# A change to a kernel

A Trainium2 kernel in Tile. Each change is traced through the code before it is run; then its result is given, and at the end why.

## The inputs

From the reference program:

~~~python
kernel_name = 'mk_conv_preact_d2_conv_nchw64_e1c7c7'
def setup_inputs(seed: int = 0):
    np.random.seed(seed)
    _w = jnp.asarray
    def _rec_inputs():
        import jax
        import jax.numpy as jnp
        _gk = jax.random.key(seed)
        x = -0.0006537 + 1.001 * jax.random.normal(jax.random.fold_in(_gk, 1), (4, 64, 96, 96), jnp.float32)
        return x
    x = _rec_inputs()
    def _L0_conv_setup():
        import jax, jax.numpy as jnp
        import numpy as np
        key = jax.random.key(seed)
        ks = jax.random.split(key, 10)
        B, C, H, W = (4, 64, 96, 96)
        C8 = C // 8
        R = C // 16
        s = 0.05
        return {'x': jax.random.normal(ks[0], (B, C, H, W), dtype=jnp.float32), 'wq': jax.random.normal(ks[1], (C8, C), dtype=jnp.float32) * s, 'bq': jnp.zeros((C8,), dtype=jnp.float32), 'wk': jax.random.normal(ks[2], (C8, C), dtype=jnp.float32) * s, 'bk': jnp.zeros((C8,), dtype=jnp.float32), 'wv': jax.random.normal(ks[3], (C, C), dtype=jnp.float32) * s, 'bv': jnp.zeros((C,), dtype=jnp.float32), 'ca_w1': jax.random.normal(ks[4], (R, C), dtype=jnp.float32) * s, 'ca_w2': jax.random.normal(ks[5], (C, R), dtype=jnp.float32) * s}
    _L0_conv_all = _L0_conv_setup()
    _L0_conv_in = {k: v for k, v in _L0_conv_all.items() if k in ('wq', 'bq', 'wk', 'bk', 'wv', 'bv', 'ca_w1', 'ca_w2', )}
    del _L0_conv_all
    def _L1_conv_setup():
        import jax, jax.numpy as jnp
        import numpy as np
        key = jax.random.key(seed)
        ks = jax.random.split(key, 5)
        B, C_in, C_out, H, W, k = (16, 64, 64, 256, 256, 16)
        scale = 1.0 / (C_in * C_out)
        return {'u': jax.random.normal(ks[0], (B, C_in, H, W), dtype=jnp.float32), 'W_pos_re': scale * jax.random.normal(ks[1], (C_in, C_out, k, k), dtype=jnp.float32), 'W_pos_im': scale * jax.random.normal(ks[2], (C_in, C_out, k, k), dtype=jnp.float32), 'W_neg_re': scale * jax.random.normal(ks[3], (C_in, C_out, k, k), dtype=jnp.float32), 'W_neg_im': scale * jax.random.normal(ks[4], (C_in, C_out, k, k), dtype=jnp.float32)}
    _L1_conv_all = _L1_conv_setup()
    _L1_conv_in = {k: v for k, v in _L1_conv_all.items() if k in ('W_pos_re', 'W_pos_im', 'W_neg_re', 'W_neg_im', )}
    del _L1_conv_all
    return {
        "x": x,
        "L0_conv_wq": _L0_conv_in["wq"],
        "L0_conv_bq": _L0_conv_in["bq"],
        "L0_conv_wk": _L0_conv_in["wk"],
        "L0_conv_bk": _L0_conv_in["bk"],
        "L0_conv_wv": _L0_conv_in["wv"],
        "L0_conv_bv": _L0_conv_in["bv"],
        "L0_conv_ca_w1": _L0_conv_in["ca_w1"],
        "L0_conv_ca_w2": _L0_conv_in["ca_w2"],
        "L1_conv_W_pos_re": _L1_conv_in["W_pos_re"],
        "L1_conv_W_pos_im": _L1_conv_in["W_pos_im"],
        "L1_conv_W_neg_re": _L1_conv_in["W_neg_re"],
        "L1_conv_W_neg_im": _L1_conv_in["W_neg_im"],
    }
~~~

## The kernel

This version passes the check below. Parts that the changes do not touch are left out, as marked.

~~~python
from contextlib import ExitStack
import concourse.bass as bass
import concourse.tile as tile
from concourse import mybir
from concourse._compat import with_exitstack
F32 = mybir.dt.float32
F32R = mybir.dt.float32r
AF = mybir.ActivationFunctionType
ALU = mybir.AluOpType
AX = mybir.AxisListType
PSUM = bass.MemoryType.PSUM
P = 128
B, C, H, W = 4, 64, 96, 96
N = H * W
NPAIR = B // 2
C8 = C // 8
R = C // 16
KW = 16
KH = 32
NB = 512
NBLK = N // NB
NCH = N // P
TILES = 2 * NCH
SIZE, HEAD = 7, 3
DIRECT = 7
AHEAD = 6 * SIZE
ALL = NPAIR * NBLK * TILES
ENGINES = {mybir.EngineType.PE, mybir.EngineType.Activation, mybir.EngineType.DVE}
LAG = 8
SIDE = 4
U = KH * KW * 4
UPAD = 4 * SIDE
STRIP = 8 * W
SQ = 32
NSQ = H // SQ
NSTRIP = N // STRIP
ADDED = (6, 8, 10)
GN_EPS = 1e-5
QK = 4 * C8
FIRST = {"wq": P, "wk": P, "wv": P + QK, "pav": P, "bq": 1, "bk": 1, "low": 2, "nhalf": 1,
         "bv": P, "bqk": QK}
SECOND = {"w1": 2 * R, "w2": P, "ident": P, "fw": 2 * KW, "fh": 4 * KH, "gh": 2 * H, "gw": 4 * W}
PLACE, _at = {}, 0
for _name, _n in {**FIRST, **SECOND}.items():
    PLACE[_name] = slice(_at, _at + _n)
    _at += _n
NCONST = _at
NFIRST = sum(FIRST.values())
NSLOT = 6
NLATE = 3 * NSQ * P
@with_exitstack
def tile_kernel(ctx: ExitStack, tc: tile.TileContext, x, cst, late, spec, out):
# ... lines 53 to 55 left out
    const = ctx.enter_context(tc.tile_pool(name="const", bufs=1))
    xpool = ctx.enter_context(tc.tile_pool(name="xpool", bufs=1))
    small = ctx.enter_context(tc.tile_pool(name="small", bufs=2))
    dram = ctx.enter_context(tc.tile_pool(name="dram", bufs=1, space=bass.MemoryType.DRAM))
    cs = const.tile([P, NCONST], F32, tag="cs", name="cs")
    xs = []
    for p in range(NPAIR):
        xt = xpool.tile([P, N], F32, tag=f"x{p}", name=f"x{p}")
        for s in range(9):
            cols = bass.ts(s, N // 9)
            queue = nc.scalar if p == 0 and s % 2 else nc.sync
            queue.dma_start(xt[:, cols], xf[bass.ts(p, P), cols])
        if p == 0:
# ... lines 69 to 71 left out
    vT = xpool.tile([P, NCH, P], F32, tag="vT", name="vT")
    def named(name, rows=P):
        return cs[:rows, PLACE[name]]
    pav, nhalf, low_sb, ident = named("pav"), named("nhalf"), named("low"), named("ident")
    turn = [0]
    def evacuate(dst, src):
        turn[0] ^= 1
        if turn[0]:
            nc.vector.tensor_copy(dst, src)
        else:
            nc.scalar.copy(dst, src)
    def group_stats(stats, bank, name):
        mv = small.tile([P, 2], F32, tag=f"mv_{name}", name=f"mv_{name}", bufs=1)
        mr = small.tile([P, 2], F32, tag=f"mr_{name}", name=f"mr_{name}")
        t = small.tile([P, 1], F32, tag="t", name=f"t_{name}")
        def first():
            nc.vector.bn_aggr(mv, stats.rearrange("p s k -> p (s k)"))
        def second():
            pm = bank(f"pm_{name}")
            nc.tensor.matmul(pm[:, 0:1], pav, mv[:, 0:1], start=True, stop=True)
            nc.vector.tensor_copy(mr[:, 0:1], pm[:, 0:1])
            d = small.tile([P, 1], F32, tag="d", name=f"d_{name}")
            nc.vector.tensor_tensor(d, mv[:, 0:1], mr[:, 0:1], ALU.subtract)
            nc.vector.scalar_tensor_tensor(t, d, d, mv[:, 1:2], ALU.mult, ALU.add)
        def third():
            pv = bank(f"pv_{name}")
            last = nc.tensor.matmul(pv[:, 0:1], pav, t, start=True, stop=True)
            ve = small.tile([P, 1], F32, tag="ve", name=f"ve_{name}")
            nc.vector.tensor_scalar(ve, pv[:, 0:1], GN_EPS, None, ALU.add)
            nc.gpsimd.tensor_tensor(mr[:, 1:2], ve, nhalf, ALU.pow)
            return last
        return mr, [first, second, third], mv
    def normalize(dst, src, mr):
        nc.vector.tensor_scalar(dst, src, mr[:, 0:1], mr[:, 1:2], ALU.subtract, ALU.mult)
    class Layer1:
        def __init__(self, p, gate, bank, move, queues):
            self.p, self.gate, self.bank, self.move, self.queues = p, gate, bank, move, queues
            self.vd = dram.tile([KH, 32, KW * C], F32, tag=f"vd{p}", name=f"vd_{p}")
            self.vt = None
        def combine(self, s, old):
            cols = bass.ts(s, STRIP)
            nc.vector.scalar_tensor_tensor(xs[self.p][:, cols], xs[self.p][:, cols], self.gate,
                                           old, ALU.mult, ALU.add)
        def spread(self, mr):
            p = self.p
            self.rs = small.tile([P, 3, 2], F32, tag="rs", name=f"rs_{p}")
# ... lines 118 to 124 left out
            m = small.tile([P, 2], F32, tag="m", name=f"m_{p}")
# ... lines 126 to 129 left out
        def constant_mode(self):
            for part in range(2):
                rows = bass.ts(part, C)
                at = self.ut[rows, 2 * part:2 * part + 2]
                nc.vector.tensor_tensor(at, at, self.rs[rows, 2, :], ALU.add)
# ... lines 135 to 176 left out
    class Hidden(Layer1):
        def __init__(self, p, gate, bank, move, work):
            super().__init__(p, gate, bank, move, (nc.sync,) * 3)
            self.work = work
            self.stats = small.tile([P, 2 * NSTRIP, 6], F32, tag="stats1", name=f"stats1_{p}")
            self.olds, self.xts, self.ah = {}, {}, None
            self.xd = dram.tile([NSTRIP, P, STRIP], F32, tag=f"xd{p}", name=f"xd_{p}")
            self.ad = dram.tile([H, 2 * KW, P], F32, tag=f"ad{p}", name=f"ad_{p}")
            self.zd = dram.tile([H, 2 * KW, 2, C], F32, tag=f"zd{p}", name=f"zd_{p}")
        def more_room(self):
            room = self.work.tile([P, 2 * KW * P], F32, tag="ah", name=f"room_{self.p}")
            rooms = [room[:, bass.ts(i, KW * C)] for i in range(4)]
            self.wts = (self.wts + rooms[:3]) * (KH // 8)
            self.place_of_vt = lambda: rooms[3]
        def fetch(self, s):
            p = self.p
            self.olds[s] = self.work.tile([P, STRIP], F32, tag="old", bufs=2, name=f"old_{p}_{s}")
            nc.sync.dma_start(self.olds[s], xf[bass.ts(p, P), bass.ts(s, STRIP)])
        def result(self, s, x1d):
            cols, old = bass.ts(s, STRIP), self.olds[s]
            if s + 1 < NSTRIP:
                self.fetch(s + 1)
            self.combine(s, old)
            nc.sync.dma_start(x1d[:, cols], xs[self.p][:, cols])
            nc.vector.transpose(old, xs[self.p][:, cols])
            nc.sync.dma_start(self.xd[s], old)
            for i in (2 * s, 2 * s + 1):
                nc.vector.bn_stats(self.stats[:, i, :], xs[self.p][:, bass.ts(i, STRIP // 2)])
        def turned(self, s):
            self.xts[s] = self.work.tile([W, STRIP // W * P], F32, tag="xT", bufs=2,
                                         name=f"xT_{self.p}_{s}")
            for n in range(NSQ):
                nc.sync.dma_start(
                    self.xts[s][bass.ts(n, SQ), :].rearrange("w (h k c) -> w h k c", k=4, c=SQ),
                    self.xd[s].rearrange("(k w) (h n c) -> n w h k c", k=4, n=NSQ, c=SQ)[n])
        def stats_steps(self):
            mr, steps, _ = group_stats(self.stats, self.bank, f"l1_{self.p}")
            return steps + [lambda: self.spread(mr)]
        def along_w(self, m):
# ... lines 216 to 220 left out
            ae = self.work.tile([P, NB], F32, tag="ae", bufs=2, name=f"ae_{self.p}_{m}")
            self.move(ae, pa)
            if self.ah is None:
                self.ah = self.work.tile([P, 2 * KW * P], F32, tag="ah", name=f"ah_{self.p}")
# ... lines 225 to 231 left out
        def along_h(self, b):
# ... lines 233 to 245 left out
            t = self.work.tile([P, NB], F32, tag="ae", bufs=2, name=f"t_{self.p}_{b}")
# ... lines 247 to 254 left out
        def weights(self, rows):
            for h in rows:
                nc.sync.dma_start(self.wts[h], spec[h])
        def back_h(self, e, half, b):
            first = e * KW + half * (KW // 2)
            ks, rows = slice(first, first + KW // 2), bass.ts(b, 2 * KH)
            pz = self.bank(f"pz_{self.p}_{b}_{e}_{half}")
            nc.tensor.matmul(pz[:H, :], named("gh")[rows, bass.ts(e, H)],
                             self.vt[rows, bass.ts(half, KW // 2 * C)], start=True, stop=True)
            zt = self.work.tile([P, NB], F32, tag="ae", bufs=2, name=f"zt_{self.p}_{b}_{first}")
            self.move(zt[:H, :], pz[:H, :])
            nc.sync.dma_start(self.zd[:, ks, b, :],
                                     zt[:H, :].rearrange("h (k o) -> h k o", o=C))
            if b == 1:
                for j in range(4):
                    nc.sync.dma_start(
                        self.z[32 * j + first:32 * j + first + KW // 2, :, :],
                        self.zd[j::4, ks, :, :].rearrange("h k b o -> k h (b o)"))
        def back_w(self, i, x1d):
            s = i // 2
            cols = bass.ts(s, STRIP)
            if i % 2 == 0:
                self.old = self.work.tile([P, STRIP], F32, tag="old", bufs=2,
                                          name=f"x1_{self.p}_{s}")
                nc.sync.dma_start(self.old, x1d[:, cols])
            py = self.bank(f"py_{self.p}_{i}")
            for b in range(2):
                nc.tensor.matmul(py[bass.ts(b, C), :4 * W], self.z[:, i, bass.ts(b, C)],
                                 named("gw"), start=True, stop=True)
            o = self.old[:, bass.ts(i % 2, 4 * W)]
            nc.vector.tensor_tensor(o, py[:, :4 * W], o, ALU.add)
            if i % 2:
                nc.sync.dma_start(outf[bass.ts(self.p, P), cols], self.old)
    with tc.tile_pool(name="work", bufs=1) as work, \
            tc.tile_pool(name="kv", bufs=1) as kvp, \
            tc.tile_pool(name="q", bufs=2) as qp, \
            tc.tile_pool(name="att", bufs=1) as attp, \
            tc.tile_pool(name="ps_s", bufs=1, space=PSUM) as ps_s:
        banks = ps_s.tile([P, 8, NB], F32, tag="banks", name="banks")
        spare = [0]
        at = attp.tile([P, 14, NB], F32, tag="at", name="at")
        kT = kvp.tile([P, NBLK, NB // 2], F32R, tag="kT", name="kT")
        split = [dram.tile([NBLK, QK, 3, NB], F32, tag=f"qk{p}", name=f"qk_{p}") for p in range(NPAIR)]
        def bank_a(name):
            return banks[:, spare[0], :]
        def halves(src, bias, name):
            shape = [P, src.shape[-1]]
            u = qp.tile(shape, F32, tag="turned", name=f"full_{name}")
            h = qp.tile(shape, F32R, tag="t", name=f"high_{name}", bufs=1)
            nc.vector.tensor_scalar(u, src, bias, None, ALU.add)
            nc.vector.tensor_copy(h, u)
            return u, h
        projected = [None]
        attended = [None]
        mark = [None]
        def low_or_high(dst, u, h, is_low):
            mark[0] = nc.vector.scalar_tensor_tensor(dst, h.bitcast(F32), is_low, u,
                                                     ALU.mult, ALU.add)
        def later(step):
            with tc.issue_after(mark[0].ins):
                step()
        def keys(p, s):
            pp = bank_a(f"pk_{p}_{s}")
            for e in range(2):
                cols = bass.ts(e, P // 2)
                projected[0] = nc.tensor.matmul(
                    pp[cols, :NB // 2], named("wk")[:, cols],
                    xs[p][:, bass.ts(2 * s + e, NB // 2)], start=True, stop=True)
            ku, kh = halves(pp[:, :NB // 2], named("bk"), f"k_{p}_{s}")
            low_or_high(kT[:, s, :], ku, kh, low_sb[:, 1:2])
        def values_of(p, s, width=P + QK):
            pp = banks[:, spare[0]:spare[0] + 2, :2 * width].rearrange(
                "p h (a m) -> p h a m", a=2)
            src = xs[p][:, bass.ts(s, NB)].rearrange("p (a m h) -> p a h m", a=2, h=2)
            for h in range(2):
                for a in range(2):
                    for e in range(2):
                        projected[0] = nc.tensor.matmul(
                            pp[bass.ts(e, P // 2), h, a, :], src[:, a, h, bass.ts(e, P // 2)],
                            named("wv")[:, :width], start=True, stop=True)
            def values():
                nc.vector.tensor_tensor(
                    vT[:, 4 * s:4 * s + 4, :].rearrange("p (h a) m -> p h a m", h=2),
                    pp[:, :, :, :P],
                    named("bv").unsqueeze(1).unsqueeze(1).to_broadcast([P, 2, 2, P]), ALU.add)
            if width == P:
                return values()
            u = qp.tile([P, 2, 2, QK], F32, tag="u", name=f"u_{p}_{s}", bufs=1)
            t = qp.tile([P, 3, 2, 2, QK], F32R, tag="t", name=f"t_{p}_{s}", bufs=1)
            nc.vector.tensor_tensor(
                u, pp[:, :, :, P:].rearrange("p h a m -> p a h m"),
                named("bqk").unsqueeze(1).unsqueeze(1).to_broadcast([P, 2, 2, QK]), ALU.add)
            values()
            of = u.rearrange("p a h (b t o) -> p t b (a h) o", b=2, t=2)
            pieces = [(of[:, 1, b].unsqueeze(3).to_broadcast([P, 4, C8, 2]),
                       t[:, b].rearrange("p a h (l o y) -> p l (a h) o y", l=2, y=2))
                      for b in range(2)]
            pieces += [(of[:, 0].rearrange("p b k o -> p k b o"),
                        t[:, 2].rearrange("p a h (b o l) -> p l (a h) b o", b=2, l=2))]
            for whole, to in pieces:
                nc.vector.tensor_copy(to[:, 0], whole)
                nc.vector.tensor_tensor(to[:, 1], whole, to[:, 0].bitcast(F32), ALU.subtract)
            turned = qp.tile([P, 3, 2, NB // 8], F32, tag="turned", name=f"turned_{p}_{s}")
            nc.vector.transpose(turned.rearrange("p k a (m h) -> p (k a) h m", h=2),
                                t.rearrange("p k a h m -> p (k a) h m").bitcast(F32))
            for g in range(4):
                nc.sync.dma_start(
                    split[p][s].rearrange("r k (a g m) -> g r (k a) m", a=2, g=4)[g],
                    turned[bass.ts(g, QK)].rearrange("r k a m -> r (k a) m"))
        def known_keys(p, s):
            for r in range(4):
                nc.gpsimd.dma_start(
                    kT[bass.ts(r, QK), s, :].bitcast(F32),
                    split[p][s][:, r % 2, bass.ts(r // 2, NB // 2)])
        def queries(p, n):
            q = qp.tile([P, NB], F32R, tag="q", name=f"q_{p}_{n}")
            for i in range(8):
                nc.sync.dma_start(
                    q[bass.ts(i, QK // 2), :].bitcast(F32),
                    split[p][n][bass.ts(i // 2 % 2, QK // 2), 2, :])
            return q
        def first_queries():
            pq = bank_a("pq_first")
            projected[0] = nc.tensor.matmul(pq, named("wq"), xs[0][:, :NB], start=True, stop=True)
            qu, qh = at[:, 12, :], at[:, 13, :].bitcast(F32R)
            nc.vector.tensor_scalar(qu, pq, named("bq"), None, ALU.add)
            nc.vector.tensor_copy(qh, qu)
            q = qp.tile([P, NB], F32R, tag="q", name="q_first")
            low_or_high(q, qu, qh, low_sb[:, 0:1])
            return q
        def energies(t):
            for i in range(total[t] - sizes[t], total[t]):
                r = 32 * (i % 4)
                nc.tensor.matmul(banks[:, bank_of(i), :],
                                 kT[r:r + 32, i % TILES // 8, :].rearrange(
                                     "r (m h) -> r h m", h=2)[:, i // 4 % 2],
                                 ask[i // TILES][r:r + 32, :], start=True, stop=True)
        def bank_of(i):
            return order[burst[i]][i - total[burst[i]] + sizes[burst[i]]]
        def parts(t):
            head = heads[t]
            for lo, part in ((0, order[t][:head]), (head, order[t][head:])):
                if part:
                    yield 7 * (t % 2) + lo, min(part), len(part)
        def place(i):
            of, bank, _ = next(p for p in parts(burst[i]) if p[1] <= bank_of(i) < p[1] + p[2])
            return of + bank_of(i) - bank
        def sigmoids(t):
            for of, bank, n in parts(t):
                nc.scalar.activation(at[:, of:of + n, :], banks[:, bank:bank + n, :], AF.Sigmoid)
        def values_times(t):
            h = done[t - 1] if t else 0
            while h < done[t]:
                n = 1 if h % 2 or h + 1 == done[t] else 2
                yield h // 2, slice(h % 2 * NB // 2, (h % 2 + n) * NB // 2)
                h += n
        def attend(items):
            for pair, cols in items:
                n, j = divmod(pair, NCH)
                acc = banks[:, 7 - n % 2 * 7, :]
                for b in range(2):
                    half = slice(b * C, (b + 1) * C)
                    attended[0] = nc.tensor.matmul(
                        acc[half, cols], vT[:, j, half], at[:, place(2 * pair + b), cols],
                        start=(j == 0), stop=(j == NCH - 1 and cols.stop == NB))
                if j == NCH - 1 and cols.stop == NB:
                    p, m = divmod(n, NBLK)
                    blk = xs[p][:, bass.ts(m, NB)]
                    nc.vector.scalar_tensor_tensor(blk, acc, 1.0, blk, ALU.mult, ALU.add,
                                                   accum_out=sums[p][:, m:m + 1])
                    mark[0] = nc.vector.tensor_reduce(maxs[p][:, m:m + 1], blk, AX.X, ALU.max)
        def stats_of(p):
            stats = small.tile([P, NBLK, 6], F32, tag="stats", name=f"stats0_{p}")
            mr, steps, mv = group_stats(stats, bank_a, f"l0_{p}")
            each = [lambda s=s: nc.vector.bn_stats(stats[:, s, :], xs[p][:, bass.ts(s, NB)])
                    for s in range(NBLK)]
            norm = [lambda s=s: normalize(xs[p][:, bass.ts(s, NB)], xs[p][:, bass.ts(s, NB)], mr)
                    for s in range(NBLK)]
            return each + steps, norm, mv
        sums = [small.tile([P, NBLK], F32, tag=f"sums{p}", name=f"sums_{p}") for p in range(2)]
        maxs = [small.tile([P, NBLK], F32, tag=f"maxs{p}", name=f"maxs_{p}") for p in range(2)]
        def after(p):
            f = small.tile([P, 2], F32, tag="f", name=f"f_{p}")
            hid = small.tile([2 * R, 2], F32, tag="hid", name=f"hid_{p}")
            gate = small.tile([P, 1], F32, tag="gate", name=f"gate_{p}")
            def means():
                tot = small.tile([P, 1], F32, tag="tot", name=f"tot_{p}")
                nc.vector.tensor_reduce(tot, sums[p], AX.X, ALU.add)
                nc.vector.tensor_scalar(f[:, 0:1], tot, 1.0 / N, None, ALU.mult)
                nc.vector.tensor_reduce(f[:, 1:2], maxs[p], AX.X, ALU.max)
            def hidden():
                ph = bank_a(f"ph_{p}")
                nc.tensor.matmul(ph[:2 * R, 0:2], named("w1"), f, start=True, stop=True)
                nc.vector.tensor_scalar(hid, ph[:2 * R, 0:2], 0.0, None, ALU.max)
            def gates():
                pg = bank_a(f"pg_{p}")
                projected[0] = nc.tensor.matmul(pg[:, 0:2], named("w2", 2 * R), hid,
                                                start=True, stop=True)
                gsum = small.tile([P, 1], F32, tag="gsum", name=f"gsum_{p}")
                nc.vector.tensor_reduce(gsum, pg[:, 0:2], AX.X, ALU.add)
                nc.scalar.activation(gate, gsum, AF.Sigmoid)
            return gate, [means, hidden, gates], f
        def warm(s, n=NB):
            return nc.tensor.matmul(banks[:, 7, :n], xs[0][:, s * NB:s * NB + P], xs[0][:, s * NB:s * NB + n],
                                    start=True, stop=True)
        each, norm0, _ = stats_of(0)
        for s, step in enumerate(each):
            last = step()
            if s < NBLK:
                warm(s, NB // 2)
        with tc.issue_after(last.ins):
            warm(NBLK - 3)
        def warm_behind():
            with tc.issue_after(projected[0].ins):
                warm(NBLK - 1, NB // 2)
        norm0[0]()
        norm0[1]()
        spare[0] = 2
        keys(0, 0)
        warm_behind()
        spare[0] = 3
        q = first_queries()
        warm_behind()
        spare[0] = 0
        values_of(0, 0, P)
        warm_behind()
        together, alone, ends = {}, {}, {}
        def end(t, step):
            ends.setdefault(t, []).append(step)
        chain, ready, started = [], [0], [0]
        def follow(own, step, wait=1, since=0):
            chain.append((own, step, wait, since))
        early = []
        def fetch():
            held = xpool.tile([P, N], F32, tag="x0", name="w_early")
            early.extend(held[:, bass.ts(i, KW * C)] for i in range(9))
            for i, w in enumerate(early):
                nc.gpsimd.dma_start(w, spec[NSLOT + i])
        def second_layer(first):
            gate, steps, _ = after(0)
            end(first + 1, steps[0])
            for step in steps[1:]:
                follow(True, step, 2)
            l1 = Hidden(0, gate, bank_a, lambda dst, src: nc.vector.tensor_copy(dst, src), work)
            x1d = dram.tile([P, N], F32, tag="x1", name="x1d")
            end(first + 3, lambda: l1.fetch(0))
            for s in range(NSTRIP):
                end(first + 7 + 6 * s, lambda s=s: l1.result(s, x1d))
                end(first + 9 + 6 * s, lambda s=s: l1.turned(s))
            for m in range(H // 16):
                follow(True, lambda m=m: l1.along_w(m), 1, 22 + 12 * m)
            stats = l1.stats_steps()
            follow(None, stats[0])
            for step in stats[1:]:
                follow(True, step, 2)
            def workspace():
                ws = xpool.tile([P, N], F32, tag="x0", name="ws")
                l1.ut = ws[:, :U + UPAD]
                rows = [ws[:, U + UPAD + KW * C * i:U + UPAD + KW * C * (i + 1)]
                        for i in range(6)]
                l1.wts = rows[:5]
                l1.vms = [rows[5]] * (KH // 4)
                l1.z = ws[:, U + UPAD:U + UPAD + 3072].rearrange("q (h m) -> q h m", m=P)
                l1.weights(range(5))
            def more_room():
                l1.more_room()
                l1.weights(range(5, 8))
                l1.constant_mode()
            def mixing(q, half):
                l1.mix(q, half)
                if half and q + 2 < KH // 4:
                    l1.weights(range(4 * q + 8, 4 * q + 12))
            follow(None, workspace)
            for b in range(2):
                follow(True, lambda b=b: l1.along_h(b), 2)
            follow(None, more_room)
            for q in range(KH // 4):
                for half in range(2):
                    follow(True, lambda q=q, half=half: mixing(q, half), 2)
            for i in range(8):
                follow(True, lambda i=i: l1.back_h(i // 4, i // 2 % 2, i % 2), 2 if i else 7)
            for i in range(H // 4):
                follow(False, lambda i=i: l1.back_w(i, x1d), 2 if i else 9)
            follow(None, fetch, 30)
        each, norm1, mv1 = stats_of(1)
        again = vT.rearrange("p j m -> p (j m)")
        kept = [TILES * (NPAIR * NBLK - 1) + 2 * (STRIP // P) * (s + 1) for s in range(NSTRIP)]
        ask, asked, known, valued, normal, renewed, again_at = {0: q}, 1, 2, 2, 3, 0, 0
        heads = [HEAD]
        sizes, total, order, done, block, edges = [5], [5], [list(range(2, 7))], [], [], set()
        way = 1
        together[-1] = [None]
        while len(done) < len(sizes):
            t, was = len(done), done[-1] if done else 0
            n = max(1, -(-was // TILES))
            edge = TILES * n
            crossing = edge < min(ALL, total[t] - 1)
            block.append(n if crossing else n - 1)
            if crossing:
                edges.add(t)
                for i in range(4):
                    if n >= 10 and 4 * (n - 10) + i < NBLK:
                        end(t + 2 + i, norm1[4 * (n - 10) + i])
                    if 4 * (n - 1) + i <= NBLK:
                        end(t + 2 + i, each[4 * (n - 1) + i])
                if n in (6, 7):
                    alone[t + 3] = each[NBLK + n - 5]
                if n == NBLK:
                    second_layer(t)
                    ready[0] = started[0] = t
            elif total[t] < ALL:
                steps = together.setdefault(t, [])
                if known < DIRECT and known <= (total[t] + 2 * SIZE - 1) // 8:
                    steps.append((1, lambda s=known: keys(0, s)))
                    known += 1
                while (valued < min(NBLK, (total[t] + 4 * SIZE - 1) // 8 + 1)
                       and sum(n for n, _ in steps) <= 2):
                    steps.append((2, lambda s=valued: values_of(0, s)))
                    if valued >= DIRECT:
                        end(t, lambda s=valued: known_keys(0, s))
                    valued += 1
                while normal < min(NBLK, valued + 2):
                    end(t, norm0[normal])
                    normal += 1
                if renewed < NBLK and was >= TILES * (NBLK - 1) + 8 * (renewed + 1):
                    steps.append((2, lambda s=renewed: values_of(1, s)))
                    end(t, lambda s=renewed: known_keys(1, s))
                    renewed += 1
                if asked < NPAIR * NBLK and total[t] + AHEAD >= TILES * asked:
                    end(t, lambda n=asked: ask.update({n: queries(n // NBLK, n % NBLK)}))
                    asked += 1
                while chain and not steps and t not in alone:
                    own, step, wait, since = chain[0]
                    if t < max(ready[0] + wait, started[0] + since):
                        break
                    if own:
                        alone[t] = step
                    elif own is None:
                        end(t, step)
                    else:
                        steps.append((1, step))
                    ready[0] = t
                    chain.pop(0)
            if total[t] == ALL:
                done.append(ALL)
                break
            few = crossing or t in alone
            free = range(1, 7) if few else range(7) if block[t] % 2 == 0 else range(1, 8)
            if crossing:
                way = 1 if n % 2 else -1
            elif together.get(t - 1):
                way = -way
            heads.append(max(HEAD, sum(size for size, _ in together.get(t, ()))))
            order.append(list(free)[::way][:ALL - total[t]])
            sizes.append(len(order[-1]))
            total.append(total[t] + sizes[-1])
            to = was + sizes[-1]
            if to > total[t] - to % 2:
                to = max(total[-1] - LAG, min(to, total[t] - total[t] % 2))
            done.append(max(edge + 2, to) if crossing else min(edge, to))
            while again_at < NSTRIP and done[t] >= kept[again_at]:
                end(t, lambda s=again_at: nc.sync.dma_start(
                    again[:, bass.ts(s, STRIP)], xf[bass.ts(1, P), bass.ts(s, STRIP)]))
                again_at += 1
        T = len(sizes)
        for s in range(again_at, NSTRIP):
            end(T - 1, lambda s=s: nc.sync.dma_start(
                again[:, bass.ts(s, STRIP)], xf[bass.ts(1, P), bass.ts(s, STRIP)]))
        burst = [t for t, size in enumerate(sizes) for _ in range(size)]
        assert not chain and renewed == NBLK and asked == NPAIR * NBLK
        energies(0)
        sigmoids(0)
        later(norm0[2])
        spare[0] = 7
        keys(0, 1)
        spare[0] = 0
        values_of(0, 1)
        with tc.manual_schedule(engines=ENGINES):
            put_off = []
            for t in range(T):
                if t + 1 < T:
                    energies(t + 1)
                if t in alone:
                    spare[0] = block[t] % 2 * 7
                    alone[t]()
                items = list(values_times(t))
                old = sum(1 for pair, _ in items if t and 2 * pair < total[t - 1])
                attend(items[:old])
                if t + 1 < T:
                    sigmoids(t + 1)
                at_work = next((i for i in range(old, len(items)) if sum(
                    c.stop - c.start for _, c in items[:i]) >= (heads[min(t + 1, T - 1)] + 1) * NB // 2), len(items))
                attend(items[old:at_work])
                i = 0
                for size, step in together.get(t, ()):
                    spare[0] = min(order[t + 1][i:i + size])
                    i += size
                    step()
                attend(items[at_work:])
                put_off += ends.get(t, [])
                if t + 1 not in edges:
                    for step in put_off:
                        step()
                    put_off = []
        spare[0] = 7
        gate, steps, f = after(1)
        with tc.issue_after(attended[0].ins):
            for n in (NB, NB // 2):
                nc.tensor.matmul(banks[:, 3, :n], cs[:, :P], cs[:, :n], start=True, stop=True)
        for step in steps:
            step()
    with tc.tile_pool(name="tail", bufs=1, reuse_waits="tile") as tail, \
            ExitStack() as banks:
        def psum(name, bufs=1):
            return banks.enter_context(
                tc.tile_pool(name=name, bufs=bufs, space=PSUM, reuse_waits="tile"))
        def place_of(tag, name):
            return tail.tile([P, KW * C], F32, tag=tag, name=name)
        def weight(tag, h):
            wts[h] = place_of(tag, f"w_{h}")
            nc.gpsimd.dma_start(wts[h], spec[h])
        wts = {NSLOT + i: w for i, w in enumerate(early)}
        for h in range(NSLOT - 4):
            weight(f"w{h}", h)
        lc = tail.tile([P, NLATE], F32, tag="late", name="lc")
        nc.gpsimd.dma_start(lc, late)
        fw = lc[:, :NSQ * P]
        fh = lc[:, NSQ * P:3 * NSQ * P].rearrange("q (s m) -> q s m", s=2)
        w_mid = tail.tile([P, 4 * KW * C], F32, tag="z", name="w_mid")
        for i in range(4):
            wts[NSLOT - 4 + i] = w_mid[:, bass.ts(i, KW * C)]
            nc.gpsimd.dma_start(wts[NSLOT - 4 + i], spec[NSLOT - 4 + i])
        def occupy(n, behind, pool):
            pd = pool.tile([P, NB], F32, tag="idle", name=f"idle_{behind.ins.name}")
            with tc.issue_after(behind.ins):
                for _ in range(n):
                    nc.tensor.matmul(pd, cs[:, :P], cs[:, :NB], start=True, stop=True)
        small_bank = psum("ps_m")
        l1 = Layer1(1, gate, lambda name: small_bank.tile([P, NB], F32, tag="m", name=name),
                    evacuate, (nc.sync, nc.gpsimd, nc.scalar))
        l1.wts = wts
        occupy(4, projected[0], small_bank)
# ... lines 697 to 699 left out
        less = small.tile([P, 1], F32, tag="less", name="less")
        nc.vector.tensor_scalar(less, mv[:, 0:1], -1.0, None, ALU.mult)
        squares = small.tile([P, NSTRIP], F32, tag="squares", name="squares")
        pa_bank, pu_bank = psum("ps_w"), psum("ps_u")
        pu = [pu_bank.tile([P, NB], F32, tag=f"u{b}", name=f"pu_{b}") for b in range(2)]
# ... lines 705 to 709 left out
        for s in range(NSTRIP):
# ... lines 711 to 718 left out
            if i == 0:
                pa = pa_bank.tile([P, 2 * NB], F32, tag="a", name=f"pa_{n}", bufs=2)
# ... lines 721 to 740 left out
        var = small.tile([P, 1], F32, tag="var", name="var")
# ... lines 742 to 756 left out
        l1.ut = tail.tile([P, U + UPAD], F32, tag="u", name="u_1")
# ... lines 758 to 773 left out
        l1.vms = [tail.tile([P, KW * C], F32, tag="vm", bufs=4, name=f"vm_{q}")
# ... lines 775 to 777 left out
        l1.bank = lambda name: mix_bank.tile([P, NB], F32, tag="v", name=name, bufs=7)
# ... lines 779 to 785 left out
        pz = [[pz_bank.tile([P, NB], F32, tag=f"z{b}{i}", name=f"pz_{b}_{i}") for i in range(4)]
# ... lines 787 to 795 left out
        z = tail.tile([P, P, SQ], F32, tag="z", name="z_1")
# ... lines 797 to 803 left out
        HG = 4
        rows_of = x1.rearrange("q (j g m) -> q g j m", j=NSQ, m=HG * W)
        for g in range(SQ // HG):
            py = py_bank.tile([P, NSQ, NB], F32, tag="y", name=f"py_{g}")
# ... lines 808 to 817 left out
def _constants(l0):
    import numpy as np
    kh = np.r_[0:KH // 2, H - KH // 2:H]
# ... lines 821 to 828 left out
    def put(name, what, rows=slice(0, P)):
        a[rows, PLACE[name]] = what
    for name, w, bias in (("wq", "wq", "bq"), ("wk", "wk", "bk")):
# ... lines 832 to 846 left out
    put("bv", np.tile(l0["bv"], 2)[None, :])
# ... lines 848 to 854 left out
    put("gh", np.tile(np.concatenate(gh, 1), (2, 1)))
# ... lines 856 to 858 left out
    for c, s in ((ch, sh), (sh, -ch)):
        for n in range(NSQ):
            rows = slice(n * SQ, (n + 1) * SQ)
            m = np.concatenate([np.kron(np.eye(2), c[rows]), np.kron(np.eye(2), s[rows])], 1)
            b.append(np.tile(m, (2, 1)))
    return a, np.concatenate(b, 1).astype(np.float32)
def kernel(**inputs):
# ... lines 866 to 881 left out
    for name, a in sent.items():
        arrays[f"in_{name}_dram"] = np.ascontiguousarray(a)
        args.append(nc.dram_tensor(f"in_{name}_dram", a.shape, mybir.dt.from_np(a.dtype),
                                   kind="ExternalInput").ap())
    args.append(nc.dram_tensor("out_0_dram", (B, C, H, W), F32, kind="ExternalOutput").ap())
# ... lines 887 to 891 left out
~~~

## The check

Each version is built for the chip and then run in the instruction-level simulator with its race detector on. The run must end, and the outputs must be finite and agree with the reference within bounds. A version can fail by a data race, a semaphore race, a deadlock, NaN or inf, wrong values, a read of memory that it has not written, or a refusal by the build. The simulator fills memory that was never written with NaN and refuses most reads of bytes that still belong to an earlier tile. Tile gives a tile its slot at its first write; tiles of one tag take their slots in the order in which the code first writes them, while other ready work may be reordered; a deadlock over slots is found when the kernel is built.

## Change 1, to the kernel above

~~~diff
--- before.py
+++ after.py
@@ -21,7 +21,7 @@
 NBLK = N // NB
 NCH = N // P
 TILES = 2 * NCH
-SIZE, HEAD = 7, 3
+SIZE, HEAD = 7, 4
 DIRECT = 7
 AHEAD = 6 * SIZE
 ALL = NPAIR * NBLK * TILES
@@ -293,17 +293,10 @@
         banks = ps_s.tile([P, 8, NB], F32, tag="banks", name="banks")
         spare = [0]
         at = attp.tile([P, 14, NB], F32, tag="at", name="at")
-        kT = kvp.tile([P, NBLK, NB // 2], F32R, tag="kT", name="kT")
+        kT = kvp.tile([P, NBLK, 2, P], F32R, tag="kT", name="kT")
         split = [dram.tile([NBLK, QK, 3, NB], F32, tag=f"qk{p}", name=f"qk_{p}") for p in range(NPAIR)]
         def bank_a(name):
             return banks[:, spare[0], :]
-        def halves(src, bias, name):
-            shape = [P, src.shape[-1]]
-            u = qp.tile(shape, F32, tag="turned", name=f"full_{name}")
-            h = qp.tile(shape, F32R, tag="t", name=f"high_{name}", bufs=1)
-            nc.vector.tensor_scalar(u, src, bias, None, ALU.add)
-            nc.vector.tensor_copy(h, u)
-            return u, h
         projected = [None]
         attended = [None]
         mark = [None]
@@ -320,8 +313,16 @@
                 projected[0] = nc.tensor.matmul(
                     pp[cols, :NB // 2], named("wk")[:, cols],
                     xs[p][:, bass.ts(2 * s + e, NB // 2)], start=True, stop=True)
-            ku, kh = halves(pp[:, :NB // 2], named("bk"), f"k_{p}_{s}")
-            low_or_high(kT[:, s, :], ku, kh, low_sb[:, 1:2])
+            shape = [P, NB // 2]
+            u = qp.tile(shape, F32, tag="turned", name=f"full_k_{p}_{s}")
+            nc.vector.tensor_scalar(u.rearrange("p (h m) -> p m h", h=2),
+                                    pp[:, :NB // 2].rearrange("p (m h) -> p m h", h=2),
+                                    named("bk"), None, ALU.add)
+            def rest():
+                h = qp.tile(shape, F32R, tag="t", name=f"high_k_{p}_{s}", bufs=1)
+                nc.vector.tensor_copy(h, u)
+                low_or_high(kT[:, s, :, :].rearrange("p h m -> p (h m)"), u, h, low_sb[:, 1:2])
+            return rest
         def values_of(p, s, width=P + QK):
             pp = banks[:, spare[0]:spare[0] + 2, :2 * width].rearrange(
                 "p h (a m) -> p h a m", a=2)
@@ -338,34 +339,39 @@
                     pp[:, :, :, :P],
                     named("bv").unsqueeze(1).unsqueeze(1).to_broadcast([P, 2, 2, P]), ALU.add)
             if width == P:
-                return values()
+                values()
+                return None
             u = qp.tile([P, 2, 2, QK], F32, tag="u", name=f"u_{p}_{s}", bufs=1)
-            t = qp.tile([P, 3, 2, 2, QK], F32R, tag="t", name=f"t_{p}_{s}", bufs=1)
             nc.vector.tensor_tensor(
                 u, pp[:, :, :, P:].rearrange("p h a m -> p a h m"),
                 named("bqk").unsqueeze(1).unsqueeze(1).to_broadcast([P, 2, 2, QK]), ALU.add)
             values()
-            of = u.rearrange("p a h (b t o) -> p t b (a h) o", b=2, t=2)
-            pieces = [(of[:, 1, b].unsqueeze(3).to_broadcast([P, 4, C8, 2]),
-                       t[:, b].rearrange("p a h (l o y) -> p l (a h) o y", l=2, y=2))
-                      for b in range(2)]
-            pieces += [(of[:, 0].rearrange("p b k o -> p k b o"),
-                        t[:, 2].rearrange("p a h (b o l) -> p l (a h) b o", b=2, l=2))]
-            for whole, to in pieces:
-                nc.vector.tensor_copy(to[:, 0], whole)
-                nc.vector.tensor_tensor(to[:, 1], whole, to[:, 0].bitcast(F32), ALU.subtract)
-            turned = qp.tile([P, 3, 2, NB // 8], F32, tag="turned", name=f"turned_{p}_{s}")
-            nc.vector.transpose(turned.rearrange("p k a (m h) -> p (k a) h m", h=2),
-                                t.rearrange("p k a h m -> p (k a) h m").bitcast(F32))
-            for g in range(4):
-                nc.sync.dma_start(
-                    split[p][s].rearrange("r k (a g m) -> g r (k a) m", a=2, g=4)[g],
-                    turned[bass.ts(g, QK)].rearrange("r k a m -> r (k a) m"))
+            def rest():
+                t = qp.tile([P, 3, 2, 2, QK], F32R, tag="t", name=f"t_{p}_{s}", bufs=1)
+                of = u.rearrange("p a h (b t o) -> p t b (a h) o", b=2, t=2)
+                pieces = [(of[:, 1, b].unsqueeze(3).to_broadcast([P, 4, C8, 2]),
+                           t[:, b].rearrange("p a h (l o y) -> p l (a h) o y", l=2, y=2))
+                          for b in range(2)]
+                pieces += [(of[:, 0].rearrange("p b k o -> p k b o"),
+                            t[:, 2].rearrange("p a h (b o l) -> p l (a h) b o", b=2, l=2))]
+                for whole, to in pieces:
+                    nc.vector.tensor_copy(to[:, 0], whole)
+                    nc.vector.tensor_tensor(to[:, 1], whole, to[:, 0].bitcast(F32), ALU.subtract)
+                turned = qp.tile([P, 3, 2, NB // 8], F32, tag="turned", name=f"turned_{p}_{s}")
+                nc.vector.transpose(turned.rearrange("p k a (m h) -> p (k a) h m", h=2),
+                                    t.rearrange("p k a h m -> p (k a) h m").bitcast(F32))
+                for g in range(4):
+                    nc.sync.dma_start(
+                        split[p][s].rearrange("r k (a g m) -> g r (k a) m", a=2, g=4)[g],
+                        turned[bass.ts(g, QK)].rearrange("r k a m -> r (k a) m"))
+            return rest
         def known_keys(p, s):
+            come = work.tile([P, STRIP], F32, tag="old", bufs=2, name=f"come_{p}_{s}")[:, :NB // 2]
             for r in range(4):
-                nc.gpsimd.dma_start(
-                    kT[bass.ts(r, QK), s, :].bitcast(F32),
-                    split[p][s][:, r % 2, bass.ts(r // 2, NB // 2)])
+                nc.gpsimd.dma_start(come[bass.ts(r, QK), :],
+                                    split[p][s][:, r % 2, bass.ts(r // 2, NB // 2)])
+            return lambda: nc.vector.tensor_copy(
+                kT[:, s, :, :], come.rearrange("p (m h) -> p h m", h=2))
         def queries(p, n):
             q = qp.tile([P, NB], F32R, tag="q", name=f"q_{p}_{n}")
             for i in range(8):
@@ -386,8 +392,7 @@
             for i in range(total[t] - sizes[t], total[t]):
                 r = 32 * (i % 4)
                 nc.tensor.matmul(banks[:, bank_of(i), :],
-                                 kT[r:r + 32, i % TILES // 8, :].rearrange(
-                                     "r (m h) -> r h m", h=2)[:, i // 4 % 2],
+                                 kT[r:r + 32, i % TILES // 8, i // 4 % 2, :],
                                  ask[i // TILES][r:r + 32, :], start=True, stop=True)
         def bank_of(i):
             return order[burst[i]][i - total[burst[i]] + sizes[burst[i]]]
@@ -470,7 +475,7 @@
         norm0[0]()
         norm0[1]()
         spare[0] = 2
-        keys(0, 0)
+        keys(0, 0)()
         warm_behind()
         spare[0] = 3
         q = first_queries()
@@ -481,6 +486,10 @@
         together, alone, ends = {}, {}, {}
         def end(t, step):
             ends.setdefault(t, []).append(step)
+        def arrive(t, p, s):
+            come = []
+            end(t, lambda: come.append(known_keys(p, s)))
+            end(t + 2, lambda: come[0]())
         chain, ready, started = [], [0], [0]
         def follow(own, step, wait=1, since=0):
             chain.append((own, step, wait, since))
@@ -541,9 +550,20 @@
         kept = [TILES * (NPAIR * NBLK - 1) + 2 * (STRIP // P) * (s + 1) for s in range(NSTRIP)]
         ask, asked, known, valued, normal, renewed, again_at = {0: q}, 1, 2, 2, 3, 0, 0
         heads = [HEAD]
-        sizes, total, order, done, block, edges = [5], [5], [list(range(2, 7))], [], [], set()
+        sizes, total, order, done, block, edges = [5], [5], [[4, 5, 6, 3, 2]], [], [], set()
         way = 1
-        together[-1] = [None]
+        def bank_order(few, odd, n):
+            if way < 0:
+                odd = not odd
+            if few:
+                a = [4, 5, 6, 3, 2, 1]
+            elif not odd:
+                a = [4, 5, 6, 3, 2, 1, 0]
+            elif 0 < n < HEAD:
+                a = [5, 6, 7, 4, 3, 2, 1]
+            else:
+                a = [4, 5, 6, 7, 3, 2, 1]
+            return a if way > 0 else [7 - bank for bank in a]
         while len(done) < len(sizes):
             t, was = len(done), done[-1] if done else 0
             n = max(1, -(-was // TILES))
@@ -567,18 +587,18 @@
                 if known < DIRECT and known <= (total[t] + 2 * SIZE - 1) // 8:
                     steps.append((1, lambda s=known: keys(0, s)))
                     known += 1
-                while (valued < min(NBLK, (total[t] + 4 * SIZE - 1) // 8 + 1)
+                while (valued < min(NBLK, (total[t] + 5 * SIZE - 1) // 8 + 1)
                        and sum(n for n, _ in steps) <= 2):
                     steps.append((2, lambda s=valued: values_of(0, s)))
                     if valued >= DIRECT:
-                        end(t, lambda s=valued: known_keys(0, s))
+                        arrive(t, 0, valued)
                     valued += 1
                 while normal < min(NBLK, valued + 2):
                     end(t, norm0[normal])
                     normal += 1
                 if renewed < NBLK and was >= TILES * (NBLK - 1) + 8 * (renewed + 1):
                     steps.append((2, lambda s=renewed: values_of(1, s)))
-                    end(t, lambda s=renewed: known_keys(1, s))
+                    arrive(t, 1, renewed)
                     renewed += 1
                 if asked < NPAIR * NBLK and total[t] + AHEAD >= TILES * asked:
                     end(t, lambda n=asked: ask.update({n: queries(n // NBLK, n % NBLK)}))
@@ -599,13 +619,11 @@
                 done.append(ALL)
                 break
             few = crossing or t in alone
-            free = range(1, 7) if few else range(7) if block[t] % 2 == 0 else range(1, 8)
-            if crossing:
-                way = 1 if n % 2 else -1
-            elif together.get(t - 1):
+            if together.get(t - 1):
                 way = -way
-            heads.append(max(HEAD, sum(size for size, _ in together.get(t, ()))))
-            order.append(list(free)[::way][:ALL - total[t]])
+            beside = sum(size for size, _ in together.get(t, ()))
+            heads.append(HEAD - 1 if 0 < beside < HEAD else HEAD)
+            order.append(bank_order(few, block[t] % 2, beside)[:ALL - total[t]])
             sizes.append(len(order[-1]))
             total.append(total[t] + sizes[-1])
             to = was + sizes[-1]
@@ -626,9 +644,9 @@
         sigmoids(0)
         later(norm0[2])
         spare[0] = 7
-        keys(0, 1)
+        keys(0, 1)()
         spare[0] = 0
-        values_of(0, 1)
+        values_of(0, 1)()
         with tc.manual_schedule(engines=ENGINES):
             put_off = []
             for t in range(T):
@@ -645,12 +663,16 @@
                 at_work = next((i for i in range(old, len(items)) if sum(
                     c.stop - c.start for _, c in items[:i]) >= (heads[min(t + 1, T - 1)] + 1) * NB // 2), len(items))
                 attend(items[old:at_work])
-                i = 0
+                i, put_by = 0, []
                 for size, step in together.get(t, ()):
+                    if size == 2 and i > 1:
+                        put_by.pop(0)()
                     spare[0] = min(order[t + 1][i:i + size])
                     i += size
+                    put_by += [step() or (lambda: None)]
+                attend(items[at_work:])
+                for step in put_by:
                     step()
-                attend(items[at_work:])
                 put_off += ends.get(t, [])
                 if t + 1 not in edges:
                     for step in put_off:
~~~

### Trace

Step 1. The hunks, in order.
- `HEAD` goes from 3 to 4. It feeds `heads`, `parts`, `place` and `at_work`.
- `kT` becomes `[P, NBLK, 2, P]`, the same bytes. `halves` goes.
- `keys` writes `u` (tag `turned`) in h-major order and returns `rest` (tag `t`, then `kT`).
- `values_of` returns `rest` (tags `t` and `turned`, then the DMAs into `split`), or None at width P.
- `known_keys` fills `come` (pool `work`, tag `old`, 2 slots) by DMA and returns a DVE copy into `kT`.
- `energies` indexes `kT` directly.
- The set-up calls add `()`. `arrive` puts the DMA at end t and the copy at end t+2.
- `bank_order` replaces `free` and `way`, and `together[-1]` goes. The look-ahead of `values_of` is 5*SIZE.
- The main loop collects `put_by`.

Step 2. Is the key layout the same? Formerly key column m*2+h was read through `"r (m h) -> r h m"`. Now `u.rearrange("p (h m) -> p m h", h=2)` receives `pp` viewed as (m h), so u[h*128+m] = pp[2m+h]. It goes flat into `kT[:, s, h, m]`, and `energies` reads `kT[r:r+32, s, i // 4 % 2, :]`, a [32,128] operand. The copy from `come` uses `"p (m h) -> p h m"`, which gives the same layout. The values in `split` were already written as F32R in `t`, so rounding them again on the copy changes nothing. The bytes of `come` that are read are columns 0..255, all filled by the four DMAs of 32 partitions.

Step 3. Is every part of a burst a contiguous run of banks, as `min(part), len(part)` needs?
- Way 1, head 4: [4,5,6,3] is 3..6, the rest 2,1,0. Odd: 4..7, then 3,2,1. Few: 3..6, then 2,1.
- Head 3 (beside 1..3): [4,5,6], then 3..0. Odd: [5,6,7], then 4..1.
- Way -1 mirrors by 7-bank: [3,2,1,4] is 1..4, then 5,6,7; the odd list gives 3..0, then 4..6; [2,1,0], then 3..6.
- Burst 0: [4,5,6,3] and [2] give `at` 0..3 and 4.
A truncated last list is also contiguous in each part. `heads` and `bank_order` test the same 0 < n < 4, so they agree.

Step 4. Does any list hold the accumulator bank? `acc` is bank 7 for an even block and 0 for an odd one. Way 1 even gives 0..6. Way -1 even flips `odd`, and the mirror of 1..7 is 0..6. Odd blocks get 1..7 both ways. A crossing or an `alone` trip gets 1..6, so `spare[0] = block[t] % 2 * 7` is not in the burst.

Step 5. Two-bank steps use `min(order[t+1][i:i+size])` and the next bank. For (1,2): bank 4, then [5,6]; odd 5, then [6,7]; mirrored 3, then [2,1], min 1. For (2,2) on an even list the second slice is [6,3], min 3, so banks 3 and 4 are used, not 6 and 3. Is that a fault? Bank 3 is in the head, already read by `sigmoids(t + 1)`. Bank 4 was written by the first step's matmuls and read by its two DVE adds, which precede in the trace. Both regions lie in the one tile `banks`, so the second step's matmuls wait on those reads. The first step's deferred `rest` reads `u`, not PSUM. Mirrored: [1,4], min 1, banks 1 and 2, also in the head. It costs time but gives the right data.

Step 6. Early schedule by hand, total = 5, 12, 19, 26, 33, 40, 47, 54, 61, 68...
- t=0: keys 2, values 2. t=1: 3 and 3. t=2: 4 and 4. t=3: known 5 > 39//8, so values 5 and 6.
- t=4: keys 5, values 7. t=5: keys 6, values 8. t=6: values 9, 10. t=7: values 11. t=8: none. t=9: values 12. t=10: values 13.
Keys: `rest` runs in iteration t, after `energies(t+1)`, so total[t+1] must be at most 8s. s=2: 12 and 16; s=5: 40 and 40; s=6: 47 and 48. All hold.

Step 7. Does the copy at end t+2 come too late? It follows `energies(t+3)` in the trace, so total[t+3] must be at most 8s. s=7, t=4: 54 and 56. s=8, t=5: 61 and 64. s=9, t=6: 68 and 72. s=11, t=7: 75 and 88. s=12, t=9: 89 and 96. s=13, t=10: 96 and 104. In general a block is first admitted with total[t] at most 8s-28, so total[t+3] is at most 8s-7. The last, s=17, is admitted at t=14, before the first edge at 144, so `put_off` does not delay any.

Step 8. Second image pair: `renewed` needs was at least 2448+8(s+1), and its keys are first read at 2592+8s. A delay of two or three bursts (21 tiles) plus the lag leaves about 100 tiles. Old readers of kT[s] for block 17 stand earlier in the trace, since `was` has passed them.

Step 9. Is x normalised in time, now that values run further ahead? `normal < min(NBLK, valued + 2)` after t=2 (valued 5) gives blocks up to 6, and t=3 takes 5 and 6. After t=5 (valued 9) up to 10, and t=6 takes 9 and 10. t=0 uses block 2, done by `later(norm0[2])`.

Step 10. Deferred tiles. `u` has one slot: in (2,2), `if size == 2 and i > 1: put_by.pop(0)()` runs the first `rest` before the second `u` is written. In (1,2), i is 1, so nothing is popped; the keys' `u` is in tag `turned` with two slots, and its `rest` runs before the values' `rest` takes `t` and `turned`. The `split` DMAs are traced before `put_off`, so `known_keys` reads written DRAM. A `back_w` step returns None and gets the empty lambda. `values_of(0, 0, P)` is not called twice.

Step 11. Slots of `old`. Arrivals at t, t+1, t+2 put the first copy ahead of the third DMA in the list of end t+2, because it was appended earlier. t=4,5,6 has two arrivals at t=6: a further DMA waits for a copy that is later on DVE. That copy needs only its own earlier DMA, and the DMAs are on gpsimd, outside `ENGINES`. So there is no cycle. `l1.fetch(0)` at first+3 may be listed before the copy of `come_1_17` (end first+4). It needs only an earlier slot freed; its consumer `result(0)` is at first+7, after all the copies.

Step 12. Does the new bank order disturb `at` or the accumulation? `sizes` keep 7 and 6, `done[0]` is 4, done[1] is 11, done[2] is 18, with total-1 after that. The slots of burst t-1 are consumed by `items[:old]` before `sigmoids(t+1)`. A crossing still takes edge+2, so both column halves of j=0 go in one `start=True` matmul. By the Trainium skill's account of zero regions, that keeps a second start from clearing the first half's bits. The energies of one burst each have their own bank, and a bank's next write waits for a read of it by another engine.

Step 13. Space and operands: `come` has the shape of the other `old` tiles, and `kT` is unchanged in size. An fp32 PSUM read on DVE is allowed by the Trainium skill's PSUM access table. The chain is paced from the crossing at n == 18, where no step count changed, so `assert not chain and renewed == NBLK` should still hold.

Step 14. Weighing. No fault was found. The riskiest access is the late copy into `kT`, with two tiles to spare at s=7; `(total[t] + 5 * SIZE - 1) // 8 + 1` closes it. Next is the overlap of banks 3 and 4 in (2,2), closed by the earlier DVE reads of the same tile. The forecast is that the version passes, with some doubt left about slot handling of `old` in the builder.

Verdict before the run: it passes the check (chance of passing: 85 in 100).

### Result

The version passed the check.

## Why change 1 passed

A near version deadlocked:

~~~text
DeadlockException: Deadlock detected!
Tile ws_9626 (needed by I-9627, InstDMACopy from kernel.py::257) is waiting for a slot of tag 'x0' of pool 'xpool' (bufs=1); all of that tag's slots are held by x0_67.
Tile u_0_6_427 (needed by I-429, InstTensorTensor from kernel.py::346) is waiting for a slot of tag 'u' of pool 'q' (bufs=1); all of that tag's slots are held by u_0_5_415.
Tile q_0_2_1368 (needed by I-1369, InstDMACopy from kernel.py::378) is waiting for a slot of tag 'q' of pool 'q' (bufs=2); all of that tag's slots are held by q_0_1_966, q_first_178.
If the tiles on a line above must be live at the same time, raise bufs= for their tag or give some of them another tag.
[cut]
~~~

From that version to this one (the hunks that bear on the fault; 5 others are left out):

~~~diff
--- before.py
+++ after.py
@@ -666,11 +666,12 @@
                 i, put_by = 0, []
                 for size, step in together.get(t, ()):
+                    if size == 2 and i > 1:
+                        put_by.pop(0)()
                     spare[0] = min(order[t + 1][i:i + size])
                     i += size
-                    put_by.append(step())
+                    put_by += [step() or (lambda: None)]
                 attend(items[at_work:])
                 for step in put_by:
-                    if step:
-                        step()
+                    step()
                 put_off += ends.get(t, [])
                 if t + 1 not in edges:
~~~

The fragile place is two `values_of` steps in one trip, now that `rest` is deferred. At t=3 `total[t]` is 26, keys 5 are not due (`39 // 8` is 4), and blocks 5 and 6 are both admitted. Tag `u` has `bufs=1`. All reads of `u_0_5` are in its `rest`, so that must be issued before the first write of `u_0_6`. `if size == 2 and i > 1: put_by.pop(0)()` does this: at the second step i is 2.

The near version only appended and ran every `rest` after `attend(items[at_work:])`. A look-ahead of `4 * SIZE`, as before the change, would admit the same two blocks: `53 // 8 + 1` is 7. Its message says `u_0_6_427`, needed by I-429, waits for tag `u`, held by `u_0_5_415`. DVE is in `ENGINES` of `manual_schedule`, so the write of `u_0_6` stood ahead of the reads that free `u_0_5`. The `x0` and `q` lines are likely work stuck behind this.

The deciding rule, one slot freed by its last reader under fixed order, comes from the code and the message. Moving the `tile()` calls of `h` and `t` changes nothing here, since the slot is given at the first write. The look-ahead and `t + 2` do not bear on this deadlock either.

On a chip. No chip run of this version is shown, and a pass in the simulator leaves that open.

The trace in hindsight. The forecast was right. Step 10 decided it: it names the single slot of `u` and the line that runs the first `rest` early. Step 14 nevertheless ranks the late copy into `kT` as riskiest, and the near run shows the slot of `u` was the place that broke.

Step 12 is false in "with total-1 after that": at the first crossing, t=21, `total[t]` is 152 and `done` is `max(146, 150)`, which is 150, total-2. The argument about the crossing does not need it.

Step 7 is false in its general bound. Blocks 7, 8 and 9 are admitted late, because a trip takes few steps, with `total[t]` 33, 40 and 47 against 28, 36 and 44. Its own figures of 54, 61 and 68 exceed 8s-7 but stay within the needed 8s.

Step 14 is false in crediting `5 * SIZE` with closing the case of s=7: with `4 * SIZE` block 7 is also admitted at t=4, since `60 // 8 + 1` is 8. Step 1 is loose in saying that `bank_order` replaces `way`: `way` stays, and its reset at a crossing goes.

The recounts of steps 3, 5, 6 and 9 and the single figures of step 7 agree with the code. Step 13 guessed that the assert holds, and the pass settles it, along with the doubt about the slots of `old` in step 14.

To carry over. When part of a step is deferred under a fixed engine order, take each trip that runs two such steps and check, for every tag with `bufs=1`, that the last reader of the first tile is issued before the first write of the second.
